# A change to a kernel

A Trainium2 kernel in raw Bass. Each change is traced through the code before it is run; then its result is given, and at the end why.

## The inputs

From the reference program:

~~~python
kernel_name = 'mk_rec_standalone_d1_rec_r8_1de338'
_drawn_inputs = setup_inputs
def setup_inputs(seed: int=0):
    np.random.seed(seed)
    _w = jnp.asarray
    def _rec_inputs():
        import jax
        import jax.numpy as jnp
        _rk = jax.random.key(seed)
        r_hist_items = -0.000161372 + 0.999968 * jax.random.normal(jax.random.fold_in(_rk, 1), (2048, 200, 128), jnp.float32)
        r_hist_mask = jax.random.bernoulli(jax.random.fold_in(_rk, 2), 0.5013, (2048, 200))
        r_hist_age_hours = jax.random.uniform(jax.random.fold_in(_rk, 3), (2048, 200), jnp.float32, 0.0, 168)
        r_hist_popularity = jax.random.uniform(jax.random.fold_in(_rk, 4), (2048, 200), jnp.float32, 0.0, 0.999999)
        return (r_hist_items, r_hist_mask, r_hist_age_hours, r_hist_popularity)
    r_hist_items, r_hist_mask, r_hist_age_hours, r_hist_popularity = _rec_inputs()
    def _L0_rec_setup():
        import jax, jax.numpy as jnp
        import numpy as np
        B, T, D = (512, 200, 128)
        K_SHORT = 5
        key = jax.random.key(seed)
        ks = jax.random.split(key, 8)
        hist_items = jax.random.normal(ks[0], (B, T, D), dtype=jnp.float32)
        hist_mask = jax.random.randint(ks[1], (B, T), 0, 2).astype(bool)
        hist_mask = hist_mask.at[:, 0].set(True)
        hist_age_hours = jax.random.uniform(ks[2], (B, T), dtype=jnp.float32) * 168.0
        hist_popularity = jax.random.uniform(ks[3], (B, T), dtype=jnp.float32)
        s = 1.0 / float(np.sqrt(D))
        Wq = jax.random.normal(ks[4], (D, D), dtype=jnp.float32) * s
        Wk = jax.random.normal(ks[5], (D, D), dtype=jnp.float32) * s
        Wv = jax.random.normal(ks[6], (D, D), dtype=jnp.float32) * s
        gate_w = jax.random.normal(ks[7], (1, 2), dtype=jnp.float32) * 0.5
        gate_b = jnp.zeros((1,), dtype=jnp.float32)
        ln_gamma = jnp.ones((D,), dtype=jnp.float32)
        ln_beta = jnp.zeros((D,), dtype=jnp.float32)
        decay_alpha = jnp.asarray(0.05, dtype=jnp.float32)
        return {'hist_items': hist_items, 'hist_mask': hist_mask, 'hist_age_hours': hist_age_hours, 'hist_popularity': hist_popularity, 'Wq': Wq, 'Wk': Wk, 'Wv': Wv, 'gate_w': gate_w, 'gate_b': gate_b, 'ln_gamma': ln_gamma, 'ln_beta': ln_beta, 'decay_alpha': decay_alpha}
    _L0_rec_all = _L0_rec_setup()
    _L0_rec_in = {k: v for k, v in _L0_rec_all.items() if k in ('Wq', 'Wk', 'Wv', 'gate_w', 'gate_b', 'ln_gamma', 'ln_beta', 'decay_alpha')}
    del _L0_rec_all
    return {'r_hist_items': r_hist_items, 'r_hist_mask': r_hist_mask, 'r_hist_age_hours': r_hist_age_hours, 'r_hist_popularity': r_hist_popularity, 'L0_rec_Wq': _L0_rec_in['Wq'], 'L0_rec_Wk': _L0_rec_in['Wk'], 'L0_rec_Wv': _L0_rec_in['Wv'], 'L0_rec_gate_w': _L0_rec_in['gate_w'], 'L0_rec_gate_b': _L0_rec_in['gate_b'], 'L0_rec_ln_gamma': _L0_rec_in['ln_gamma'], 'L0_rec_ln_beta': _L0_rec_in['ln_beta'], 'L0_rec_decay_alpha': _L0_rec_in['decay_alpha']}
def setup_inputs(seed=0):
    import zlib
    import numpy as np
    out = dict(_drawn_inputs(seed))
    spreads = {'L0_rec_ln_gamma': (1.0, 0.2), 'L0_rec_ln_beta': (0.0, 0.1)}
    factors = {'r_hist_popularity': 64.0, 'L0_rec_gate_w': 8.0}
    for name, (base, spread) in spreads.items():
        noise = np.random.default_rng([zlib.crc32(name.encode()), seed]).standard_normal(out[name].shape)
        drawn = base * np.exp(spread * noise) if base else spread * noise
        out[name] = jnp.asarray(drawn.astype(out[name].dtype))
    for name, factor in factors.items():
        out[name] = (out[name] * factor).astype(out[name].dtype)
    return out
~~~

## The kernel

This version passes the check below. Parts that the changes do not touch are left out, as marked.

~~~python
from contextlib import ExitStack
import concourse.bass as bass
from concourse import mybir
F32 = mybir.dt.float32
BF16 = mybir.dt.bfloat16
I32 = mybir.dt.int32
U8 = mybir.dt.uint8
ALU = mybir.AluOpType
ACT = mybir.ActivationFunctionType
AX_X = mybir.AxisListType.X
P = 128
USERS_PER_CHUNK = 16
CHUNKS = 4
PAIR = 2
STRIP = P // CHUNKS
GROUP = USERS_PER_CHUNK * CHUNKS
BLOCKS = P // USERS_PER_CHUNK
WINDOW = 5
X_SLOTS = 3
UNROLL = 6
TILE_RING = UNROLL // 2
FIRST_LOOP, LOOPS = 5, 4
MASKED = -1.0e30
HALVES = 2
SV = 13
SV_HALF = (SV + 1) // 2
class Step:
    def __init__(self, const, it=None, stride=UNROLL):
        self.const, self.it, self.stride = const, it, stride
    def __add__(self, n):
        return Step(self.const + n, self.it, self.stride)
    def __sub__(self, n):
        return self + -n
    def per(self, n):
        return Step(self.const // n, self.it, self.stride // n)
    def times(self, factor, plus=0):
        if self.it is None:
            return factor * self.const + plus
        return self.it * (factor * self.stride) + (factor * self.const + plus)
    def due(self, factor, plus=0):
        return self.it is not None or factor * self.const + plus > 0
    def inside(self, first, end):
        return self.it is not None or first <= self.const < end
def run_steps(eng, step, first, last):
    for i in range(first, FIRST_LOOP):
        step(Step(i))
    with eng.Fori(0, LOOPS) as it:
        for u in range(UNROLL):
            step(Step(FIRST_LOOP + u, it))
    for i in range(FIRST_LOOP + UNROLL * LOOPS, last + 1):
        step(Step(i))
def build(nc, items, mask, age, popularity, Wq, Wk, Wv, gate_w, gate_b, ln_gamma, ln_beta, decay_alpha, out):
    USERS, T, D = items.shape
    J = T // BLOCKS
    HALF = [0, (J + 1) // 2, J]
    GROUPS = USERS // GROUP
    TILES = USERS // P
    SP_ = J - SV
    SCALE = 1.0 / float(D) ** 0.5
    assert D == P and GROUPS >= FIRST_LOOP + UNROLL * LOOPS
    items_g = items.rearrange("(g c b) (t j) d -> g (b t) c (j d)", c=CHUNKS, b=USERS_PER_CHUNK, t=BLOCKS)
    rows = items.rearrange("u t d -> (u t) d")
# ... lines 63 to 67 left out
    with ctx:
        def sb(name, shape, dt=F32):
            return ctx.enter_context(nc.sbuf_tensor(name, shape, dt))
        def ps(name):
            return ctx.enter_context(nc.psum_tensor(name, [P, 512], F32))
        def sem(name):
            return ctx.enter_context(nc.semaphore(name))
# ... lines 75 to 104 left out
        row_base = sb("row_base", [P, 1])
        win_w = sb("win_w", [P, WINDOW])
        gate_win = [sb(f"gate_win{s}", [P, WINDOW]) for s in range(TILE_RING)]
        gate_long = [sb(f"gate_long{s}", [P, 1]) for s in range(TILE_RING)]
        row_idx = [sb(f"row_idx{s}", [P, 1], I32) for s in range(TILE_RING)]
        window = sb("window", [P, WINDOW, D])
        user = sb("user", [P, D])
        stats = sb("stats", [P, 6])
# ... lines 113 to 120 left out
        tiny = sb("tiny", [P, 2])
        qk = sb("qk", [P, D])
        wv_t = sb("wv_t", [P, D])
        gamma = sb("gamma", [P, D])
        beta = sb("beta", [P, D])
        gw = sb("gw", [P, 2])
        gb = sb("gb", [P, 1])
        alpha = sb("alpha", [P, 8])
        wq_sb, wk_sb, wv_sb = [products[0][:, n, :] for n in range(3)]
        sums_ps = [ps("sums_ps0"), ps("sums_ps1")]
        query_ps = [ps("query_ps0"), ps("query_ps1")]
        attn_ps = ps("attn_ps")
        turn_ps = ps("turn_ps")
        max_ps = ps("max_ps")
        val_ps = ps("val_ps")
        dens_ps = attn_ps[:, 0:PAIR * (D + 1)].rearrange("p (h w) -> p h w", h=PAIR)[:, :, D]
        mean_t_ps = turn_ps[:, 0:PAIR * USERS_PER_CHUNK]
        max_t_ps = max_ps[0:CHUNKS, 0:P]
        max_p_ps = max_ps[:, P:P + CHUNKS]
        attended_t_ps = val_ps[:, 0:P]
        long_ps = max_ps[:, P + CHUNKS:P + CHUNKS + D]
        x_loaded = [[sem(f"x_loaded{s}_{n}") for n in range(2 * HALVES)] for s in range(X_SLOTS)]
        x_free = sem("x_free")
        users_loaded = sem("users_loaded")
        consts_loaded = sem("consts_loaded")
        consts_built = sem("consts_built")
        consts_cast = sem("consts_cast")
        weights_ps = sem("weights_ps")
        weights_ready = sem("weights_ready")
        psum_cleared = sem("psum_cleared")
        alpha_v = sem("alpha_v")
        alpha_a = sem("alpha_a")
        mask_w_ready = sem("mask_w_ready")
        sums_ready = sem("sums_ready")
        sums_copied = sem("sums_copied")
        mean_turned = sem("mean_turned")
        mean_copied = sem("mean_copied")
        query_ready = sem("query_ready")
        query_copied = sem("query_copied")
        products_ready = sem("products_ready")
        scored_a = sem("scored_a")
# ... lines 162 to 208 left out
        def spread_count(k):
            return k.per(TILE_RING).times(16 * CHUNKS, 16 * CHUNKS)
        @block.sync
        def _(sp):
            def load_users(k):
                if k.due(2):
                    sp.wait_ge(ctx_sums, k.times(2))
                sp.sem_inc(held_sync, 1)
                if k.due(1):
                    sp.wait_ge(age_exp_ready, k.times(1))
                sp.sem_inc(held_sync, 1)
                at = k.times(1)
                sp.dma_start(mask_n[:, :], mask_t[at]).then_inc(users_loaded, 16)
                sp.dma_start(age_n[:, :], age_t[at]).then_inc(users_loaded, 16)
                sp.dma_start(pop_n[:, :], pop_t[at]).then_inc(users_loaded, 16)
            def load_rows(g, h):
                if g.due(2, h + 1 - 2 * X_SLOTS):
                    sp.wait_ge(x_free, g.times(2, h + 1 - 2 * X_SLOTS))
                sp.sem_inc(held_sync, 1)
                for q in range(HALVES):
                    sp.dma_start(x[g.const % X_SLOTS][:, PAIR * h:PAIR * (h + 1), HALF[q]:HALF[q + 1], :]
                                 .rearrange("p c j d -> p c (j d)"),
                                 items_g[g.times(1)][:, PAIR * h:PAIR * (h + 1), HALF[q] * D:HALF[q + 1] * D])\
                      .then_inc(x_loaded[g.const % X_SLOTS][HALVES * h + q], 16)
            def spread_logs(k, h):
                if h == 0:
                    sp.wait_ge(logs_summed, k.times(1, 1))
                    sp.sem_inc(held_sync, 1)
                    sp.wait_ge(scale_ready, k.times(1, 1))
                    sp.sem_inc(held_sync, 1)
                for c in range(CHUNKS):
                    first = (h * CHUNKS + c) * USERS_PER_CHUNK
                    sp.dma_start(logs_p[(2 * k.const + h) % UNROLL][:, c, :],
                                 logs_n[first:first + USERS_PER_CHUNK, :, :])\
                      .then_inc(logs_spread[k.const % TILE_RING][h], 16)
            def step(i):
                if i.const % 2 == 0 and i.inside(-2, GROUPS - 2):
                    load_users((i + 2).per(2))
                if i.inside(0, GROUPS):
                    load_rows(i, 0)
                if i.const % 2 == 1 and i.inside(-1, GROUPS - 1):
                    spread_logs((i + 1).per(2), 1)
                if i.inside(0, GROUPS):
                    load_rows(i, 1)
                if i.const % 2 == 0 and i.inside(-2, GROUPS - 2):
                    spread_logs((i + 2).per(2), 0)
            run_steps(sp, step, -2, GROUPS - 1)
        @block.gpsimd
        def _(pool):
            nc.gpsimd.memset(ident[:, :], 0.0).then_inc(consts_built, 1)
            nc.gpsimd.memset(pick[:, :, :], 0.0).then_inc(consts_built, 1)
            nc.gpsimd.memset(own[:, :], 1.0).then_inc(consts_built, 1)
            nc.gpsimd.memset(ones8[:, :], 1.0).then_inc(consts_built, 1)
            nc.gpsimd.memset(tiny[:, 0:1], 1e-12).then_inc(consts_built, 1)
            nc.gpsimd.memset(tiny[:, 1:2], 1e-5).then_inc(consts_built, 1)
            nc.gpsimd.iota(times_i, [[1, T]], base=0, channel_multiplier=0).then_inc(consts_built, 1)
            nc.gpsimd.iota(base_i[:, :], [[0, 1]], base=0, channel_multiplier=T).then_inc(consts_built, 1)
            pool.wait_ge(consts_built, 8)
            nc.gpsimd.affine_select(out=ident[:, :], in_=ident[:, :], compare_op=ALU.not_equal, fill=1.0, base=0,
                                    pattern=[[-1, P]], channel_multiplier=1).then_inc(consts_built, 1)
            nc.gpsimd.affine_select(out=own[:, :], in_=own[:, :], compare_op=ALU.is_ge, fill=0.0, base=0,
                                    pattern=[[-BLOCKS, USERS_PER_CHUNK]], channel_multiplier=1).then_inc(consts_built, 1)
# ... lines 271 to 277 left out
            nc.gpsimd.affine_select(out=own[:, :], in_=own[:, :], compare_op=ALU.is_ge, fill=0.0, base=BLOCKS - 1,
                                    pattern=[[BLOCKS, USERS_PER_CHUNK]], channel_multiplier=-1)\
                .then_inc(consts_built, 1)
            pool.wait_ge(weights_ps, 2)
            def multiply(g, c):
                pool.wait_ge(query_copied, g.times(2, c // PAIR + 1))
                if g.due(CHUNKS, c + 1 - 2):
                    pool.wait_ge(scored_a, g.times(CHUNKS, c + 1 - 2))
                nc.gpsimd.tensor_tensor(products[c % 2][:, :, :], x[g.const % X_SLOTS][:, c, SV:J, :],
                                        query_sb[c // PAIR][:, c % PAIR:c % PAIR + 1, :].to_broadcast([P, SP_, D]), ALU.mult)\
                    .then_inc(products_ready, 1)
            def mask_decay(k):
# ... lines 290 to 300 left out
            def sum_logs(k):
                pool.wait_ge(log_ready, k.times(1, 1))
                pool.wait_ge(penalty_ready, k.times(1, 1))
                nc.gpsimd.tensor_tensor(logs_n[:, :, 0:J], decay[:, :].rearrange("p (t j) -> p t j", t=BLOCKS),
                                        logs_n[:, :, 0:J], ALU.add)\
                    .then_inc(logs_summed, 1)
            def fetch_windows(k, first, end):
                if first == 0:
                    pool.wait_ge(row_idx_ready, k.times(1, 1))
                    if k.due(WINDOW + 1):
                        pool.wait_ge(short_sums, k.times(WINDOW + 1))
                    pool.sem_inc(held_gpsimd, 1)
                for w in range(first, end):
                    nc.gpsimd.indirect_dma_start(
                        out=window[:, w, :], out_offset=None, in_=rows[:, :],
                        in_offset=bass.IndirectOffsetOnAxis(ap=row_idx[k.const % TILE_RING][:, 0:1], axis=0),
                        element_offset=w * D).then_inc(window_loaded, 16)
            def step(i):
                even, odd = i.const % 2 == 0, i.const % 2 == 1
                fetch, kf = even and i.inside(4, GROUPS + 4), (i - 4).per(2)
                if even and i.inside(-2, GROUPS - 2):
                    sum_logs((i + 2).per(2))
                if (i - 1).inside(0, GROUPS):
                    multiply(i - 1, 2)
                if fetch:
                    fetch_windows(kf, 0, 2)
                if (i - 1).inside(0, GROUPS):
                    multiply(i - 1, 3)
                if fetch:
                    fetch_windows(kf, 2, 4)
                if i.inside(0, GROUPS):
                    multiply(i, 0)
                if odd and i.inside(-3, GROUPS - 3):
                    mask_decay((i + 3).per(2))
                if fetch:
                    fetch_windows(kf, 4, WINDOW)
                if i.inside(0, GROUPS):
                    multiply(i, 1)
            run_steps(pool, step, -3, GROUPS + 2)
        @block.scalar
        def _(act):
            nc.scalar.preload_act_table_set("natural_log_exp_and_others")
            act.dma_start(wq_sb, Wq).then_inc(consts_loaded, 16)
            act.dma_start(wk_sb, Wk).then_inc(consts_loaded, 16)
            act.dma_start(wv_sb, Wv).then_inc(consts_loaded, 16)
            act.dma_start(alpha[:, 0:1], decay_alpha.to_broadcast([P, 1])).then_inc(consts_loaded, 16)
            act.dma_start(gw[:, :], gate_w.to_broadcast([P, 2])).then_inc(consts_loaded, 16)
            act.dma_start(gb[:, :], gate_b.to_broadcast([P, 1])).then_inc(consts_loaded, 16)
            act.dma_start(gamma[:, :], ln_gamma.to_broadcast([P, D])).then_inc(consts_loaded, 16)
            act.dma_start(beta[:, :], ln_beta.to_broadcast([P, D])).then_inc(consts_loaded, 16)
            act.wait_ge(alpha_v, 2)
            nc.scalar.activation(alpha[:, 3:4], alpha[:, 2:3], ACT.Exp, scale=-1.0).then_inc(alpha_a, 1)
            act.wait_ge(alpha_a, 1)
            nc.scalar.activation(alpha[:, 4:5], alpha[:, 3:4], ACT.Ln, bias=1.0).then_inc(alpha_a, 1)
            act.wait_ge(alpha_v, 5)
            act.wait_ge(consts_built, 8)
            def exp_age(k):
                act.wait_ge(users_loaded, k.times(48, 48))
                if k.due(1):
                    act.wait_ge(logs_summed, k.times(1))
                nc.scalar.activation(decay[:, :], age_n[:, :], ACT.Exp, scale=alpha[:, 7:8]).then_inc(age_exp_ready, 1)
            def log_decay(k):
                act.wait_ge(decay_ready, k.times(1, 1))
                nc.scalar.activation(decay[:, :], decay[:, :], ACT.Ln, bias=tiny[:, 0:1]).then_inc(log_ready, 1)
            def exp_gate(k):
                act.wait_ge(gate_chain, k.times(5, 5))
                nc.scalar.activation(ez, abs_z, ACT.Exp, scale=-1.0).then_inc(gate_exp, 1)
            def sum_products(g, c, first, end):
                if first == 0:
                    act.wait_ge(products_ready, g.times(CHUNKS, c + 1))
                for j in range(first, end):
                    ins = nc.scalar.activation(products[c % 2][:, j, :], products[c % 2][:, j, :], ACT.Copy,
                                               accum_out=raw[g.const % 2][:, c, SV + j:SV + j + 1])
                if end == SP_:
                    ins.then_inc(scored_a, 1)
            def exponentials(g):
                act.wait_ge(shifted, g.times(1, 1))
                if g.due(1):
                    act.wait_ge(exp_sums_ready, g.times(1))
                if g.due(1):
                    act.wait_ge(attn_w_ready, g.times(1))
                nc.scalar.activation(exps[:, :, :], logits[:, :, :], ACT.Exp).then_inc(exps_ready, 1)
            def copy_attended(g):
                act.wait_ge(inv_den_ready, g.times(1, 1))
                if g.due(1):
                    act.wait_ge(attended_turned, g.times(1))
                for h in range(2):
                    ins = nc.scalar.activation(attended[:, h, :], attn_ps[:, (D + 1) * h:(D + 1) * h + D], ACT.Copy,
                                               scale=inv_den[:, h:h + 1])
                ins.then_inc(attended_ready, 1)
            def copy_attended_t(k):
                act.wait_ge(attended_turned, k.times(2, 2))
                if k.due(1):
                    act.wait_ge(long_ready, k.times(1))
                nc.scalar.activation(attended_t[:, :], attended_t_ps, ACT.Copy).then_inc(attended_copied, 1)
            def copy_sums(g, h):
                act.wait_ge(sums_ready, g.times(2, h + 1))
                if g.due(2, h):
                    act.wait_ge(mean_turned, g.times(2, h))
                nc.scalar.activation(sums_sb[:, :], sums_ps[h][:, 0:D], ACT.Copy).then_inc(sums_copied, 1)
            def copy_mean(g, h):
                act.wait_ge(mean_turned, g.times(2, h + 1))
                if g.due(2, h):
                    act.wait_ge(query_ready, g.times(2, h))
                nc.scalar.activation(mean_t[:, :, :], mean_t_ps.rearrange("p (b t) -> p b t", t=1)
                                     .to_broadcast([P, PAIR * USERS_PER_CHUNK, BLOCKS]), ACT.Copy)\
                    .then_inc(mean_copied, 1)
            def copy_query(g, h):
                if g.due(CHUNKS, PAIR * (h + 1) - CHUNKS):
                    act.wait_ge(products_ready, g.times(CHUNKS, PAIR * (h + 1) - CHUNKS))
                act.wait_ge(query_ready, g.times(2, h + 1))
                nc.scalar.activation(query_sb[h][:, :, :].rearrange("p c d -> p (c d)"), query_ps[h][:, 0:PAIR * D],
                                     ACT.Copy).then_inc(query_copied, 1)
            def inverse_deviation(k):
                act.wait_ge(stats_ready, k.times(2, 2))
                nc.scalar.activation(ln_var, mean_var1, ACT.Ln, bias=tiny[:, 1:2]).then_inc(ln_var_ready, 1)
                act.wait_ge(ln_var_ready, k.times(1, 1))
                nc.scalar.activation(rstd, ln_var, ACT.Exp, scale=-0.5).then_inc(rstd_ready, 1)
            def store(k):
                act.wait_ge(result_ready, k.times(1, 1))
                act.dma_start(out_t[k.times(1)], result[:, :]).then_inc(stored, 16)
            def step(i):
                even, odd = i.const % 2 == 0, i.const % 2 == 1
                load, behind = i.inside(0, GROUPS), (i - 1).inside(0, GROUPS)
                gates, kg = odd and i.inside(-1, GROUPS - 1), (i + 1).per(2)
                prepare, kp = odd and i.inside(-3, GROUPS - 3), (i + 3).per(2)
                finish, kf = odd and i.inside(5, GROUPS + 5), (i - 5).per(2)
                if even and i.inside(6, GROUPS + 6):
                    store((i - 6).per(2))
                if load:
                    copy_sums(i, 0)
                if behind:
                    sum_products(i - 1, 2, 0, 6)
                if load:
                    copy_mean(i, 0)
                if behind:
                    sum_products(i - 1, 2, 6, SP_)
                if load:
                    copy_query(i, 0)
                if even and i.inside(4, GROUPS + 4):
                    copy_attended_t((i - 4).per(2))
                if behind:
                    sum_products(i - 1, 3, 0, SP_)
                if gates:
                    exp_gate(kg)
                if finish:
                    inverse_deviation(kf)
                if prepare:
                    exp_age(kp)
                if load:
                    copy_sums(i, 1)
                    sum_products(i, 0, 0, 6)
                    copy_mean(i, 1)
                    sum_products(i, 0, 6, SP_)
                if prepare:
                    log_decay(kp)
                if load:
                    sum_products(i, 1, 0, 2)
                if behind:
                    exponentials(i - 1)
                if load:
                    copy_query(i, 1)
                    sum_products(i, 1, 2, SP_)
                if (i - 2).inside(0, GROUPS):
                    copy_attended(i - 2)
            run_steps(act, step, -3, GROUPS + 4)
            act.wait_ge(stored, 16 * TILES)
        @block.tensor
        def _(pe):
            pe.wait_ge(consts_loaded, 16 * 8)
            pe.wait_ge(consts_built, 13)
            pe.matmul(max_ps[:, 0:D], wq_sb, wk_sb, start=True, stop=True).then_inc(weights_ps, 1)
            pe.transpose(val_ps[:, 0:D], wv_sb, ident[:, :]).then_inc(weights_ps, 1)
            pe.wait_ge(weights_ready, 2)
            pe.wait_ge(psum_cleared, 4)
            def masked_sums(g, h, q):
                if q == 0:
                    pe.wait_ge(mask_w_ready, g.times(1, 1))
                    if g.due(2, h - 1):
                        pe.wait_ge(sums_copied, g.times(2, h - 1))
                pe.wait_ge(x_loaded[g.const % X_SLOTS][HALVES * h + q], g.per(X_SLOTS).times(16, 16))
                first, end = HALF[q], HALF[q + 1]
                for j in range(first, end):
                    for c in range(PAIR):
                        at = STRIP * (2 * c + j % 2)
# ... lines 486 to 490 left out
            def turn_sums(g, h):
                pe.wait_ge(sums_copied, g.times(2, h + 1))
                pe.matmul(mean_t_ps, sums_sb[:, :], pick[:, :, :].rearrange("p c b -> p (c b)"),
                          start=True, stop=True).then_inc(mean_turned, 1)
            def queries(g, h):
                pe.wait_ge(mean_copied, g.times(2, h + 1))
                if g.due(2 * CHUNKS, 2 * (PAIR * (h + 1) - CHUNKS)):
                    pe.wait_ge(scored_v, g.times(2 * CHUNKS, 2 * (PAIR * (h + 1) - CHUNKS)))
                for c in range(PAIR):
                    users = mean_t[:, USERS_PER_CHUNK * c:USERS_PER_CHUNK * (c + 1), :]
                    mm = pe.matmul(query_ps[h][:, D * c:D * (c + 1)], users.rearrange("p b t -> p (b t)"),
                                   qk[:, :], start=True, stop=True)
                mm.then_inc(query_ready, 1)
            def turn_maxes(g):
                pe.wait_ge(maxes_ready, g.times(1, 1))
                pe.transpose(max_t_ps, maxes[:, :], ident[:, :]).then_inc(maxes_turned, 1)
            def spread_gmax(g):
                pe.wait_ge(gmax_ready, g.times(2, 2))
                pe.matmul(max_p_ps, gmax_wide[:, :, :].rearrange("c b t -> c (b t)"),
                          ident[0:CHUNKS, 0:CHUNKS], start=True, stop=True).then_inc(gmax_spread, 1)
            def attention_sums(g, h, first, end):
                if h == 0 and first == 0:
                    pe.wait_ge(attn_w_ready, g.times(1, 1))
                    if g.due(1):
# ... lines 515 to 533 left out
            def turn_attended(g):
                pe.wait_ge(attended_ready, g.times(1, 1))
                if g.per(2).due(1):
                    pe.wait_ge(attended_copied, g.per(2).times(1))
                for h in range(2):
                    at = GROUP * (g.const % 2) + PAIR * USERS_PER_CHUNK * h
# ... lines 540 to 542 left out
            def project_values(k):
                pe.wait_ge(attended_copied, k.times(1, 1))
                pe.wait_ge(shifted, k.times(2, 4 if (k + 1).inside(0, TILES) else 2))
                pe.matmul(long_ps, attended_t[:, :], wv_t[:, :], start=True, stop=True).then_inc(long_ready, 1)
            def step(i):
                load, attend, g = i.inside(0, GROUPS), (i - 2).inside(0, GROUPS), i - 2
                if i.const % 2 == 1 and i.inside(5, GROUPS + 5):
                    project_values((i - 5).per(2))
                if load:
                    masked_sums(i, 0, 0)
                    masked_sums(i, 0, 1)
                if attend:
                    attention_sums(g, 0, 0, 8)
                if load:
                    turn_sums(i, 0)
                if attend:
                    attention_sums(g, 0, 8, J)
                if load:
                    queries(i, 0)
                if (i - 3).inside(0, GROUPS):
                    turn_attended(i - 3)
                if load:
                    masked_sums(i, 1, 0)
                    masked_sums(i, 1, 1)
                if attend:
                    attention_sums(g, 1, 0, 8)
                if load:
                    turn_sums(i, 1)
                if attend:
                    attention_sums(g, 1, 8, 16)
                if (i - 1).inside(0, GROUPS):
                    turn_maxes(i - 1)
                if attend:
                    attention_sums(g, 1, 16, J)
                    softmax_denominators(g)
                if (i - 1).inside(0, GROUPS):
                    spread_gmax(i - 1)
                if load:
                    queries(i, 1)
            run_steps(pe, step, 0, GROUPS + 3)
        @block.vector
        def _(dve):
            for bank in (sums_ps[0], sums_ps[1], attn_ps):
                nc.vector.memset(bank[:, :], 0.0).then_inc(psum_cleared, 1)
            dve.wait_ge(psum_cleared, 3)
            nc.vector.memset(dens_ps, 1.0).then_inc(psum_cleared, 1)
            dve.wait_ge(consts_built, 8)
            nc.vector.tensor_copy(times[:, :], times_i).then_inc(consts_cast, 1)
            nc.vector.tensor_copy(row_base[:, :], base_i[:, :]).then_inc(consts_cast, 1)
            dve.wait_ge(consts_loaded, 16 * 8)
            nc.vector.tensor_scalar(alpha[:, 1:2], alpha[:, 0:1], -1.0, None, ALU.mult).then_inc(alpha_v, 1)
            dve.wait_ge(alpha_v, 1)
            nc.vector.tensor_tensor(alpha[:, 2:3], alpha[:, 0:1], alpha[:, 1:2], ALU.max).then_inc(alpha_v, 1)
            nc.vector.tensor_scalar(alpha[:, 5:6], alpha[:, 0:1], 0.0, None, ALU.max).then_inc(alpha_v, 1)
            dve.wait_ge(alpha_v, 3)
            dve.wait_ge(alpha_a, 2)
            nc.vector.tensor_tensor(alpha[:, 6:7], alpha[:, 5:6], alpha[:, 4:5], ALU.add).then_inc(alpha_v, 1)
            dve.wait_ge(alpha_v, 4)
            nc.vector.tensor_scalar(alpha[:, 7:8], alpha[:, 6:7], 1e-6, -1.0, ALU.add, ALU.mult).then_inc(alpha_v, 1)
            dve.wait_ge(weights_ps, 2)
            nc.vector.tensor_copy(qk[:, :], max_ps[:, 0:D]).then_inc(weights_ready, 1)
            nc.vector.tensor_copy(wv_t[:, :], val_ps[:, 0:D]).then_inc(weights_ready, 1)
            dve.wait_ge(consts_cast, 2)
            def build_mask_weights(g):
                k = g.per(2)
                dve.wait_ge(logs_spread[k.const % TILE_RING][g.const % 2], spread_count(k))
                if g.due(2, -2):
                    dve.wait_ge(sums_ready, g.times(2, -2))
                logs = logs_p[g.const % UNROLL]
                for c in range(CHUNKS):
                    w = nc.vector.scalar_tensor_tensor(
                        out=mask_w[g.const % 2][:, c, :, :],
                        in0=logs[:, c, 0:J].rearrange("p (j b) -> p j b", b=1).to_broadcast([P, J, USERS_PER_CHUNK]),
                        scalar=MASKED / 2,
                        in1=own[:, :].rearrange("p (j b) -> p j b", j=1).to_broadcast([P, J, USERS_PER_CHUNK]),
                        op0=ALU.is_gt, op1=ALU.mult)
                w.then_inc(mask_w_ready, 1)
            def score(g, c, first, end):
                h = c // PAIR
                if first == 0 and c % PAIR == 0:
                    dve.wait_ge(query_copied, g.times(2, h + 1))
                for j in range(first, end):
                    if j in (0, SV_HALF):
                        if g.due(2 * CHUNKS, 2 * c - 1 + (j > 0)):
                            dve.wait_ge(scored_v, g.times(2 * CHUNKS, 2 * c - 1 + (j > 0)))
                    ins = nc.vector.tensor_tensor_reduce(
                        unused_v[:, j, :], x[g.const % X_SLOTS][:, c, j, :], query_ps[h][:, D * (c % PAIR):D * (c % PAIR + 1)],
                        1.0, 0.0, ALU.mult, ALU.add, raw[g.const % 2][:, c, j:j + 1])
                    if j in (SV_HALF - 1, SV - 1):
                        ins.then_inc(scored_v, 1)
            def scale_logits(g):
# ... lines 634 to 638 left out
                nc.vector.tensor_tensor(logits[:, :, :], raw[g.const % 2][:, :, :],
                                        logs[:, :, J:J + 1].to_broadcast([P, CHUNKS, J]), ALU.mult)\
                    .then_inc(logits_scaled, 1)
            def add_logs(g):
                dve.wait_ge(logits_scaled, g.times(1, 1))
                nc.vector.tensor_tensor(logits[:, :, :], logits[:, :, :], logs_p[g.const % UNROLL][:, :, 0:J], ALU.add)\
                    .then_inc(logits_ready, 1)
            def partition_maxes(g):
                dve.wait_ge(logits_ready, g.times(1, 1))
                nc.vector.tensor_reduce(maxes[:, :], logits[:, :, :], AX_X, ALU.max).then_inc(maxes_ready, 1)
            def user_maxes(g):
                dve.wait_ge(maxes_turned, g.times(1, 1))
                nc.vector.tensor_reduce(gmax[:, :], max_t_ps.rearrange("c (b t) -> c b t", t=BLOCKS), AX_X, ALU.max)\
                    .then_inc(gmax_ready, 1)
            def widen_maxes(g):
                dve.wait_ge(gmax_ready, g.times(2, 1))
                nc.vector.tensor_copy(gmax_wide[:, :, :], gmax[:, :].rearrange("c (b t) -> c b t", t=1)
                                      .to_broadcast([CHUNKS, USERS_PER_CHUNK, BLOCKS])).then_inc(gmax_ready, 1)
            def shift(g):
                dve.wait_ge(gmax_spread, g.times(1, 1))
                nc.vector.tensor_tensor(logits[:, :, :], logits[:, :, :],
                                        max_p_ps.rearrange("p (c j) -> p c j", j=1).to_broadcast([P, CHUNKS, J]),
                                        ALU.subtract).then_inc(shifted, 1)
            def build_attention_weights(g):
                dve.wait_ge(exps_ready, g.times(1, 1))
                if g.due(2):
                    dve.wait_ge(x_free, g.times(2))
                nc.vector.tensor_tensor(
                    attn_w[:, :, :, :].rearrange("p c j b -> p (c j) b"),
                    exps[:, :, :].rearrange("p c (j b) -> p (c j) b", b=1).to_broadcast([P, CHUNKS * J, USERS_PER_CHUNK]),
                    own[:, :].rearrange("p (j b) -> p j b", j=1).to_broadcast([P, CHUNKS * J, USERS_PER_CHUNK]),
                    ALU.mult).then_inc(attn_w_ready, 1)
                if g.due(1):
                    dve.wait_ge(attn_sums_ready, g.times(1))
                nc.vector.tensor_reduce(exp_sums[:, :], exps[:, :, :], AX_X, ALU.add).then_inc(exp_sums_ready, 1)
            def invert_denominators(g):
                dve.wait_ge(attn_sums_ready, g.times(1, 1))
                if g.due(1):
                    dve.wait_ge(attended_ready, g.times(1))
                nc.vector.reciprocal(inv_den[:, :], dens_ps).then_inc(inv_den_ready, 1)
            def count_masks(k):
                dve.wait_ge(users_loaded, k.times(48, 48))
                if k.due(1):
                    dve.wait_ge(decay_ready, k.times(1))
                if k.due(1):
                    dve.wait_ge(penalty_ready, k.times(1))
                nc.vector.tensor_scalar(maskf[:, :], mask_n[:, :], 1.0, None, ALU.mult, ALU.add, accum_out=cnt)\
                    .then_inc(maskf_ready, 1)
            def start_scale(k):
                dve.wait_ge(maskf_ready, k.times(1, 1))
                nc.vector.tensor_scalar(cnt_eps, cnt, 1e-6, None, ALU.add).then_inc(scale_chain, 1)
            def invert_scale(k):
                dve.wait_ge(scale_chain, k.times(2, 1))
                nc.vector.reciprocal(inv_eps, cnt_eps).then_inc(scale_chain, 1)
            def place_scale(k):
                dve.wait_ge(scale_chain, k.times(2, 2))
                kk = k - 1
                if kk.inside(0, TILES):
                    dve.wait_ge(logs_spread[kk.const % TILE_RING][0], spread_count(kk))
                    dve.wait_ge(logs_spread[kk.const % TILE_RING][1], spread_count(kk))
                nc.vector.tensor_scalar(logs_n[:, :, J], ones8[:, :], inv_eps, SCALE, ALU.mult, ALU.mult)\
                    .then_inc(scale_ready, 1)
            def bound_counts(k):
                dve.wait_ge(maskf_ready, k.times(1, 1))
                nc.vector.tensor_scalar(cnt1, cnt, 1.0, None, ALU.max).then_inc(user_counts, 1)
                nc.vector.tensor_scalar(cnt_min, cnt, 1.0, None, ALU.min).then_inc(user_counts, 1)
            def invert_counts(k):
                dve.wait_ge(user_counts, k.times(2, 2))
                nc.vector.tensor_scalar(denom, cnt1, float(WINDOW), None, ALU.min).then_inc(user_derived, 1)
                nc.vector.reciprocal(inv_min, cnt_min).then_inc(user_derived, 1)
                nc.vector.tensor_scalar(below[:, :], times[:, :], cnt1, None, ALU.is_lt).then_inc(user_windows, 1)
            def place_windows(k):
                dve.wait_ge(user_derived, k.times(2, 2))
                nc.vector.tensor_tensor(start, cnt1, denom, ALU.subtract).then_inc(user_windows, 1)
                nc.vector.reciprocal(inv_denom, denom).then_inc(user_windows, 1)
            def window_weights(k):
                dve.wait_ge(user_windows, k.times(4, 3))
                if k.due(1):
                    dve.wait_ge(row_base_moved, k.times(1))
                if k.due(16 * WINDOW, 16 * WINDOW * (1 - TILE_RING)):
                    dve.wait_ge(window_loaded, k.times(16 * WINDOW, 16 * WINDOW * (1 - TILE_RING)))
                nc.vector.tensor_tensor(row_idx[k.const % TILE_RING][:, :], start, row_base[:, :], ALU.add)\
                    .then_inc(row_idx_ready, 1)
                nc.vector.tensor_scalar(win_w[:, :], times[:, 0:WINDOW], denom, inv_denom, ALU.is_lt, ALU.mult)\
                    .then_inc(user_windows, 1)
                nc.vector.scalar_tensor_tensor(out=below[:, :], in0=times[:, :], scalar=start, in1=below[:, :],
                                               op0=ALU.is_ge, op1=ALU.mult).then_inc(lastk_ready, 1)
            def window_sums(k):
                dve.wait_ge(row_idx_ready, k.times(1, 1))
                nc.vector.tensor_scalar(row_base[:, :], row_base[:, :], float(P * T), None, ALU.add)\
                    .then_inc(row_base_moved, 1)
                dve.wait_ge(lastk_ready, k.times(1, 1))
# ... lines 731 to 735 left out
            def gate_logit_pop(k):
                dve.wait_ge(ctx_sums, k.times(2, 2))
                nc.vector.tensor_scalar(z1, pop_sum, gw[:, 0:1], None, ALU.mult).then_inc(gate_chain, 1)
            def gate_logit_age(k):
                dve.wait_ge(gate_chain, k.times(5, 1))
                nc.vector.scalar_tensor_tensor(out=z2, in0=age_sum, scalar=gw[:, 1:2], in1=z1, op0=ALU.mult,
                                               op1=ALU.add).then_inc(gate_chain, 1)
            def gate_logit(k):
                dve.wait_ge(gate_chain, k.times(5, 2))
                nc.vector.tensor_scalar(z, z2, inv_denom, gb[:, 0:1], ALU.mult, ALU.add).then_inc(gate_chain, 1)
            def gate_magnitude(k):
                dve.wait_ge(gate_chain, k.times(5, 3))
                nc.vector.scalar_tensor_tensor(out=abs_z, in0=z, scalar=-1.0, in1=z, op0=ALU.mult, op1=ALU.max)\
                    .then_inc(gate_chain, 1)
                nc.vector.tensor_scalar(positive, z, 0.0, None, ALU.is_ge).then_inc(gate_chain, 1)
            def gate_denominator(k):
                dve.wait_ge(gate_exp, k.times(1, 1))
                nc.vector.tensor_scalar(e1, ez, 1.0, None, ALU.add).then_inc(gate_tail, 1)
            def gate_large(k):
                dve.wait_ge(gate_tail, k.times(6, 1))
                nc.vector.reciprocal(large, e1).then_inc(gate_tail, 1)
            def gate_small(k):
                dve.wait_ge(gate_tail, k.times(6, 2))
                nc.vector.tensor_tensor(small, ez, large, ALU.mult).then_inc(gate_tail, 1)
            def gate_gap(k):
                dve.wait_ge(gate_tail, k.times(6, 3))
                nc.vector.tensor_tensor(gap, large, small, ALU.subtract).then_inc(gate_tail, 1)
            def gate_value(k):
                dve.wait_ge(gate_tail, k.times(6, 4))
                nc.vector.scalar_tensor_tensor(out=gate, in0=gap, scalar=positive, in1=small, op0=ALU.mult,
                                               op1=ALU.add).then_inc(gate_tail, 1)
            def gate_rest(k):
                dve.wait_ge(gate_tail, k.times(6, 5))
                nc.vector.tensor_scalar(omg, gate, -1.0, 1.0, ALU.mult, ALU.add).then_inc(gate_tail, 1)
            def gate_weights(k):
                dve.wait_ge(user_windows, k.times(4, 4))
                nc.vector.tensor_scalar(gate_win[k.const % TILE_RING][:, :], win_w[:, :], gate, None, ALU.mult)\
                    .then_inc(gates_ready, 1)
                dve.wait_ge(gate_tail, k.times(6, 6))
                nc.vector.tensor_tensor(gate_long[k.const % TILE_RING][:, :], omg, inv_min, ALU.mult)\
                    .then_inc(gates_ready, 1)
            def short_term(k, w):
                if w == 0:
                    dve.wait_ge(window_loaded, k.times(16 * WINDOW, 16 * WINDOW))
                    dve.wait_ge(gates_ready, k.times(2, 2))
                    nc.vector.tensor_scalar(user[:, :], window[:, 0, :], gate_win[k.const % TILE_RING][:, 0:1], None,
                                            ALU.mult).then_inc(short_sums, 1)
                else:
                    dve.wait_ge(short_sums, k.times(WINDOW + 1, w))
                    nc.vector.scalar_tensor_tensor(out=user[:, :], in0=window[:, w, :],
                                                   scalar=gate_win[k.const % TILE_RING][:, w:w + 1], in1=user[:, :],
                                                   op0=ALU.mult, op1=ALU.add).then_inc(short_sums, 1)
            def add_long_term(k):
                dve.wait_ge(long_ready, k.times(1, 1))
                dve.wait_ge(short_sums, k.times(WINDOW + 1, WINDOW))
                nc.vector.scalar_tensor_tensor(out=user[:, :], in0=long_ps, scalar=gate_long[k.const % TILE_RING][:, 0:1],
                                               in1=user[:, :], op0=ALU.mult, op1=ALU.add).then_inc(short_sums, 1)
            def measure(k):
                dve.wait_ge(short_sums, k.times(WINDOW + 1, WINDOW + 1))
                nc.vector.bn_stats(stats[:, :], user[:, :]).then_inc(stats_ready, 1)
            def measure_all(k):
                dve.wait_ge(stats_ready, k.times(2, 1))
                dve.sem_inc(held_vector, 1)
                nc.vector.bn_aggr(mean_var, stats[:, :]).then_inc(stats_ready, 1)
            def normalise(k):
                dve.wait_ge(rstd_ready, k.times(1, 1))
                if k.due(16):
                    dve.wait_ge(stored, k.times(16))
                nc.vector.tensor_scalar(result[:, :], user[:, :], mean_var0, rstd, ALU.subtract, ALU.mult)\
                    .then_inc(normed_ready, 1)
            def scale_normed(k):
                dve.wait_ge(normed_ready, k.times(2, 1))
                nc.vector.tensor_tensor(result[:, :], result[:, :], gamma[:, :], ALU.mult).then_inc(normed_ready, 1)
            def add_beta(k):
                dve.wait_ge(normed_ready, k.times(2, 2))
                nc.vector.tensor_tensor(result[:, :], result[:, :], beta[:, :], ALU.add).then_inc(result_ready, 1)
            def step(i):
                g, d, odd = i - 1, i - 1, i.const % 2 == 1
                behind, ahead = g.inside(0, GROUPS), i.inside(0, GROUPS)
                logs, kl = not odd and i.inside(-2, GROUPS - 2), (i + 2).per(2)
                prepare, kp = odd and i.inside(-3, GROUPS - 3), (i + 3).per(2)
                gates, kg = odd and i.inside(-1, GROUPS - 1), (i + 1).per(2)
                finish, kf = odd and i.inside(5, GROUPS + 5), (i - 5).per(2)
                def part(c, first, end):
                    if c >= PAIR and behind:
                        score(g, c, first, end)
                    if c < PAIR and ahead:
                        score(i, c, first, end)
                part(2, 0, 2)
                if logs:
                    bound_counts(kl)
                if gates:
                    window_weights(kg)
                part(2, 2, 5)
                if gates:
                    window_sums(kg)
                if logs:
                    invert_counts(kl)
                if finish:
                    short_term(kf, 0)
                part(2, 5, 8)
                if logs:
                    place_windows(kl)
                if finish:
                    short_term(kf, 1)
                part(2, 8, 11)
                if finish:
                    short_term(kf, 2)
                part(2, 11, SV)
                part(3, 0, 2)
                if finish:
                    short_term(kf, 3)
                part(3, 2, 5)
                if gates:
                    gate_logit_pop(kg)
                if finish:
                    short_term(kf, 4)
                part(3, 5, 8)
                if gates:
                    gate_logit_age(kg)
                if finish:
                    add_long_term(kf)
                part(3, 8, 11)
                if gates:
                    gate_logit(kg)
                if finish:
                    measure(kf)
                part(3, 11, SV)
                if gates:
                    gate_magnitude(kg)
                if finish:
                    measure_all(kf)
                if prepare:
                    count_masks(kp)
                part(0, 0, 2)
                if (i + 1).inside(0, GROUPS):
                    build_mask_weights(i + 1)
                if prepare:
                    start_scale(kp)
                part(0, 2, 5)
                if prepare:
                    invert_scale(kp)
                if behind:
                    scale_logits(d)
                part(0, 5, 7)
                if prepare:
                    place_scale(kp)
                if behind:
                    add_logs(d)
                part(0, 7, 9)
                if behind:
                    partition_maxes(d)
                if finish:
                    normalise(kf)
                part(0, 9, SV)
                if behind:
                    user_maxes(d)
                if finish:
                    scale_normed(kf)
                if gates:
                    gate_denominator(kg)
# ... lines 897 to 899 left out
                if finish:
                    add_beta(kf)
                if gates:
                    gate_large(kg)
# ... lines 904 to 923 left out
                part(1, 11, SV)
            run_steps(dve, step, -3, GROUPS + 3)
_INS = ["r_hist_items", "r_hist_mask", "r_hist_age_hours", "r_hist_popularity", "L0_rec_Wq", "L0_rec_Wk",
        "L0_rec_Wv", "L0_rec_gate_w", "L0_rec_gate_b", "L0_rec_ln_gamma", "L0_rec_ln_beta", "L0_rec_decay_alpha"]
def kernel(**inputs):
# ... lines 929 to 933 left out
    for name in _INS:
# ... lines 935 to 938 left out
        args.append(nc.dram_tensor(f"in_{name}_dram", a.shape, mybir.dt.from_np(a.dtype), kind="ExternalInput").ap())
    users, _, dims = inputs["r_hist_items"].shape
    out = nc.dram_tensor("out_0_dram", (users, dims), F32, kind="ExternalOutput").ap()
# ... lines 942 to 945 left out
~~~

## The check

Each version is built for the chip and then run in the instruction-level simulator with its race detector on. The run must end, and the outputs must be finite and agree with the reference within bounds. A version can fail by a data race, a semaphore race, a deadlock, NaN or inf, wrong values, a read of memory that it has not written, or a refusal by the build. The simulator fills memory that was never written with NaN and refuses most reads of bytes that still belong to an earlier tile.

## Change 1, to the kernel above

~~~diff
--- before.py
+++ after.py
@@ -143,6 +143,7 @@
         x_free = sem("x_free")
         users_loaded = sem("users_loaded")
         consts_loaded = sem("consts_loaded")
+        alpha_loaded = sem("alpha_loaded")
         consts_built = sem("consts_built")
         consts_cast = sem("consts_cast")
         weights_ps = sem("weights_ps")
@@ -242,17 +243,20 @@
                                  logs_n[first:first + USERS_PER_CHUNK, :, :])\
                       .then_inc(logs_spread[k.const % TILE_RING][h], 16)
             def step(i):
-                if i.const % 2 == 0 and i.inside(-2, GROUPS - 2):
-                    load_users((i + 2).per(2))
-                if i.inside(0, GROUPS):
-                    load_rows(i, 0)
-                if i.const % 2 == 1 and i.inside(-1, GROUPS - 1):
+                even, odd = i.const % 2 == 0, i.const % 2 == 1
+                if even and i.inside(-2, GROUPS - 2):
+                    spread_logs((i + 2).per(2), 0)
+                if i.inside(0, GROUPS - 1):
+                    load_rows(i + 1, 0)
+                if odd and i.inside(-1, GROUPS - 1):
                     spread_logs((i + 1).per(2), 1)
-                if i.inside(0, GROUPS):
-                    load_rows(i, 1)
-                if i.const % 2 == 0 and i.inside(-2, GROUPS - 2):
-                    spread_logs((i + 2).per(2), 0)
-            run_steps(sp, step, -2, GROUPS - 1)
+                if i.inside(-1, GROUPS - 1):
+                    load_rows(i + 1, 1)
+                if odd and i.inside(-1, GROUPS - 3):
+                    load_users((i + 3).per(2))
+            load_users(Step(0))
+            load_rows(Step(0), 0)
+            run_steps(sp, step, -2, GROUPS - 2)
         @block.gpsimd
         def _(pool):
             nc.gpsimd.memset(ident[:, :], 0.0).then_inc(consts_built, 1)
@@ -317,7 +321,7 @@
                         element_offset=w * D).then_inc(window_loaded, 16)
             def step(i):
                 even, odd = i.const % 2 == 0, i.const % 2 == 1
-                fetch, kf = even and i.inside(4, GROUPS + 4), (i - 4).per(2)
+                fetch, kf = even and i.inside(4, GROUPS), (i - 4).per(2)
                 if even and i.inside(-2, GROUPS - 2):
                     sum_logs((i + 2).per(2))
                 if (i - 1).inside(0, GROUPS):
@@ -336,14 +340,16 @@
                     fetch_windows(kf, 4, WINDOW)
                 if i.inside(0, GROUPS):
                     multiply(i, 1)
+                if even and not fetch and i.inside(4, GROUPS + 4):
+                    fetch_windows(kf, 0, WINDOW)
             run_steps(pool, step, -3, GROUPS + 2)
         @block.scalar
         def _(act):
             nc.scalar.preload_act_table_set("natural_log_exp_and_others")
+            act.dma_start(alpha[:, 0:1], decay_alpha.to_broadcast([P, 1])).then_inc(alpha_loaded, 16)
             act.dma_start(wq_sb, Wq).then_inc(consts_loaded, 16)
             act.dma_start(wk_sb, Wk).then_inc(consts_loaded, 16)
             act.dma_start(wv_sb, Wv).then_inc(consts_loaded, 16)
-            act.dma_start(alpha[:, 0:1], decay_alpha.to_broadcast([P, 1])).then_inc(consts_loaded, 16)
             act.dma_start(gw[:, :], gate_w.to_broadcast([P, 2])).then_inc(consts_loaded, 16)
             act.dma_start(gb[:, :], gate_b.to_broadcast([P, 1])).then_inc(consts_loaded, 16)
             act.dma_start(gamma[:, :], ln_gamma.to_broadcast([P, D])).then_inc(consts_loaded, 16)
@@ -467,7 +473,7 @@
             act.wait_ge(stored, 16 * TILES)
         @block.tensor
         def _(pe):
-            pe.wait_ge(consts_loaded, 16 * 8)
+            pe.wait_ge(consts_loaded, 16 * 7)
             pe.wait_ge(consts_built, 13)
             pe.matmul(max_ps[:, 0:D], wq_sb, wk_sb, start=True, stop=True).then_inc(weights_ps, 1)
             pe.transpose(val_ps[:, 0:D], wv_sb, ident[:, :]).then_inc(weights_ps, 1)
@@ -589,7 +595,7 @@
             dve.wait_ge(consts_built, 8)
             nc.vector.tensor_copy(times[:, :], times_i).then_inc(consts_cast, 1)
             nc.vector.tensor_copy(row_base[:, :], base_i[:, :]).then_inc(consts_cast, 1)
-            dve.wait_ge(consts_loaded, 16 * 8)
+            dve.wait_ge(alpha_loaded, 16)
             nc.vector.tensor_scalar(alpha[:, 1:2], alpha[:, 0:1], -1.0, None, ALU.mult).then_inc(alpha_v, 1)
             dve.wait_ge(alpha_v, 1)
             nc.vector.tensor_tensor(alpha[:, 2:3], alpha[:, 0:1], alpha[:, 1:2], ALU.max).then_inc(alpha_v, 1)
@@ -599,9 +605,6 @@
             nc.vector.tensor_tensor(alpha[:, 6:7], alpha[:, 5:6], alpha[:, 4:5], ALU.add).then_inc(alpha_v, 1)
             dve.wait_ge(alpha_v, 4)
             nc.vector.tensor_scalar(alpha[:, 7:8], alpha[:, 6:7], 1e-6, -1.0, ALU.add, ALU.mult).then_inc(alpha_v, 1)
-            dve.wait_ge(weights_ps, 2)
-            nc.vector.tensor_copy(qk[:, :], max_ps[:, 0:D]).then_inc(weights_ready, 1)
-            nc.vector.tensor_copy(wv_t[:, :], val_ps[:, 0:D]).then_inc(weights_ready, 1)
             dve.wait_ge(consts_cast, 2)
             def build_mask_weights(g):
                 k = g.per(2)
@@ -676,6 +679,11 @@
                 if g.due(1):
                     dve.wait_ge(attended_ready, g.times(1))
                 nc.vector.reciprocal(inv_den[:, :], dens_ps).then_inc(inv_den_ready, 1)
+            def copy_weights():
+                dve.wait_ge(consts_loaded, 16 * 7)
+                dve.wait_ge(weights_ps, 2)
+                nc.vector.tensor_copy(qk[:, :], max_ps[:, 0:D]).then_inc(weights_ready, 1)
+                nc.vector.tensor_copy(wv_t[:, :], val_ps[:, 0:D]).then_inc(weights_ready, 1)
             def count_masks(k):
                 dve.wait_ge(users_loaded, k.times(48, 48))
                 if k.due(1):
@@ -821,6 +829,8 @@
                         score(g, c, first, end)
                     if c < PAIR and ahead:
                         score(i, c, first, end)
+                if i.it is None and i.const == -2:
+                    copy_weights()
                 part(2, 0, 2)
                 if logs:
                     bound_counts(kl)
@@ -865,11 +875,11 @@
                     gate_magnitude(kg)
                 if finish:
                     measure_all(kf)
+                if (i + 1).inside(0, GROUPS):
+                    build_mask_weights(i + 1)
                 if prepare:
                     count_masks(kp)
                 part(0, 0, 2)
-                if (i + 1).inside(0, GROUPS):
-                    build_mask_weights(i + 1)
                 if prepare:
                     start_scale(kp)
                 part(0, 2, 5)
~~~

### Trace

**Step 1. The hunks, in order.**
- New semaphore `alpha_loaded`.
- Sync queue: `load_users(Step(0))` and `load_rows(Step(0), 0)` go ahead of the loop. In `step`, the order becomes `spread_logs(.,0)`, `load_rows(i+1,0)`, `spread_logs(.,1)`, `load_rows(i+1,1)`, `load_users((i+3)/2)`. The range becomes -2 to GROUPS-2. Touches x, mask_n, age_n, pop_n, logs_p, `x_free`, `users_loaded`.
- GpSimd: the fetch spread is limited to i < GROUPS, and later fetches are issued whole at the end of the step.
- ACT queue: the alpha load goes first, on `alpha_loaded`.
- PE: `consts_loaded` threshold 16*7.
- DVE prologue: waits on `alpha_loaded`; the qk and wv_t copies leave the prologue.
- DVE: `copy_weights()` is defined, with waits of 16*7 and `weights_ps` 2, and called in step -2.
- DVE: `build_mask_weights(i+1)` moves ahead of `count_masks` and `part(0,0,2)`.

**Step 2. Constant loads.** Seven DMAs remain on `consts_loaded` (wq, wk, wv, gw, gb, gamma, beta), so 112 is the full count. `alpha_loaded` has one DMA, and 16 is its full count. The Trainium skill, page "DMA: Bandwidth & Descriptors", says only the full increment means the data has landed, and both waits ask for exactly that. alpha[:,0:1] is read on DVE after `dve.wait_ge(alpha_loaded, 16)`. gw, gb, gamma and beta are read on DVE only in steps from -1 on, after `copy_weights` has waited for 112. Closed.

**Step 3. copy_weights.** Does anything need qk or wv_t earlier, or overwrite max_ps or val_ps? PE waits `weights_ready` 2 before any step, so `queries` and `transpose` traffic into max_ps comes later. DVE step -3 needs only `users_loaded` 48, from `load_users(Step(0))`, which has no wait in front of it. PE's two opening matmuls need 112 and `consts_built` 13, neither of which depends on DVE step -2. wq_sb, wk_sb and wv_sb alias products[0]; GpSimd keeps `pool.wait_ge(weights_ps, 2)` ahead of its multiplies. No cycle here.

**Step 4. Index ranges on the sync queue.** GROUPS = 2048/64 = 32, TILES = 16.
- `load_rows(.,0)`: g=0 ahead of the loop, then i=0..30 gives g=1..31.
- `load_rows(.,1)`: i=-1..30 gives g=0..31.
- `load_users`: k=0 ahead, then odd i=-1..27 gives k=1..15.
- `spread_logs`: half 0 at i=-2..28, half 1 at i=-1..29, each k=0..15.

In the loop i+1 has constants 6 to 11 and stride 6, so the slot `g.const % 3` stays right. Every transfer is issued once, in bounds.

**Step 5. GpSimd tail.** At i=32 and 34, kf is 14 and 15; `fetch_windows(kf, 0, WINDOW)` has first == 0, so the waits on `row_idx_ready` and `short_sums` are issued. For even i from 4 to 30 the former split stays. Five DMAs per tile remain. `multiply(31, 2)` and `(31, 3)` precede the whole fetch at i=32. Nothing lost.

**Step 6. build_mask_weights moved up.** At odd DVE step i=2k-1 it needs logs_spread half 0 of tile k, issued at sync step 2k-2. At even step 2k it needs half 1 of tile k, issued after `load_rows(2k,0)`, which waits x_free 4k-5, that is half 0 of group 2k-3, used by PE in step 2k-1. PE completes that half without DVE step 2k. The move itself holds.

**Step 7. Does the later load_users close a cycle?** At sync step i=2k-3 the queue now runs `load_rows(2k-2, 1)` and then `load_users(k)`. The former order put `load_users(k)` ahead of both row loads of group 2k-2. Waits on the sync queue block everything behind them in program order.

Small trips: `load_users(1)` follows `load_rows(0,1)` and `load_users(2)` follows `load_rows(2,1)`, whose threshold is 4+2-6 = 0, so `g.due` is false and no wait is issued. `load_users(2)` waits `ctx_sums` 4 and `age_exp_ready` 2, from DVE step 1's `window_sums(1)` and ACT step -1; DVE's `count_masks(2)` comes after that `window_sums` in step 1. These trips pass.

**Step 8. k=3, sync step i=3.** `load_rows(4, 1)`: `sp.wait_ge(x_free, 2*4+2-6)`, so x_free ≥ 4. `load_users(3)` is behind it.

What raises x_free to 4? The increment is in unprinted lines of `attention_sums`. Its meaning is fixed by the printed waits: `build_attention_weights(g)` waits `x_free` 2g before overwriting attn_w, and `load_rows` overwrites the slot of group g-3 at 2(g-3)+h+1. So 4 stands for both halves of group 1 having been consumed, to j = J-1 = 24.

PE consumes group 1 in step 3 (`g = i - 2`), and the tail of its second half is `attention_sums(g, 1, 16, J)`. Printed ahead of it in the same step is `turn_maxes(i - 1)`, that is `pe.wait_ge(maxes_ready, 3)` for group 2.

**Step 9. What gives maxes_ready 3?** `partition_maxes(d)` on DVE with d = i-1 = 2, in DVE step 3, after `part(0, 7, 9)`. Earlier in that same DVE step stands `count_masks(kp)`, kp = (3+3)/2 = 3, with `dve.wait_ge(users_loaded, k.times(48, 48))` = 192. After `load_users(0)`, `(1)` and `(2)` the semaphore stands at 144. The remaining 48 come from `load_users(3)` alone.

The ring is complete: sync waits x_free 4 before issuing `load_users(3)`; PE waits maxes_ready 3 before finishing group 1; DVE waits users_loaded 192 before producing those maxes. All three queues are in program order, so no schedule escapes.

**Step 10. Check against the former order.** There `load_users(3)` came right after `load_rows(3,1)`, waiting x_free 2. That is group 0, finished in PE step 2, behind `turn_maxes(1)`, which needs DVE step 2 only. DVE step 2 is even and has no `count_masks`. That order had no ring; one group of slack was lost by the change.

**Step 11. Weighing.** The hidden lines could loosen this only if x_free reached 4 before the last nine j columns of group 1 were read, which would contradict the slot reuse it guards. The other hunks hold on the printed lines. No race is found on the way to step 3. The forecast is a hang at PE, DVE and sync step 3, certain on every schedule.

Verdict before the run: it deadlocks (chance of passing: 4 in 100).

### Result

The version deadlocked.

~~~text
DeadlockException: Deadlock detected!
simulate(): machine quiescent with 40 timeline(s) still parked — deadlock:
  Core 0: SP waits for PE, PE waits for ACT, ACT waits for SP.
  The program has branches, so an instruction said to be still to come may never run.
  Core 0: SP is stuck at I-138 (EventSemaphore, just before kernel.py:230): x_free (Sem112) is 3 and must be >= 4. PE I-3016 (Matmult, kernel.py:526) would add 1
~~~

## Trying a fix

Steps 8 and 9 found it: SP holds at `x_free` 3 of 4, ahead of `load_users(3)`. The reported ring goes through ACT: `exp_age(3)` needs `users_loaded` 192 before `copy_sums(3, 1)`, which `turn_sums(3, 1)` awaits. `load_users(k)` must precede group 2k-2's row loads.

~~~diff
--- before.py
+++ after.py
@@ -247,4 +247,6 @@
                 if even and i.inside(-2, GROUPS - 2):
                     spread_logs((i + 2).per(2), 0)
+                if odd and i.inside(-1, GROUPS - 3):
+                    load_users((i + 3).per(2))
                 if i.inside(0, GROUPS - 1):
                     load_rows(i + 1, 0)
@@ -253,6 +255,4 @@
                 if i.inside(-1, GROUPS - 1):
                     load_rows(i + 1, 1)
-                if odd and i.inside(-1, GROUPS - 3):
-                    load_users((i + 3).per(2))
             load_users(Step(0))
             load_rows(Step(0), 0)
~~~

Tile 3 now loads behind `load_rows(3, 1)`, whose threshold is 2, so `exp_age(3)` and `count_masks(3)` can run. Its own waits need only `window_sums(2)`, ahead of `count_masks(3)`, and `exp_age(2)`. The new risk is `spread_logs(2, 1)` behind it: `place_scale(3)` needs that spread, but comes after `window_sums(2)`, and `x_free` 3 was reached already. Counts and buffer guards are unchanged; an unprinted wait is the remaining risk. Chance of passing: 88 in 100.

The patched version passed the check.

The run confirms that moving `load_users` ahead cures the ring (the patched version was not run on a chip). "must precede group 2k-2's row loads" is too strong: the ring needs only `load_rows(2k-2, 1)` behind it. The top of the step also puts `load_rows(2k-2, 0)` and `spread_logs(k-1, 1)` behind the waits of `load_users(k)`. That `window_sums(2)` satisfies the `ctx_sums` wait rests on left-out lines. No hunk was tested alone.

## Why change 1 failed

The rule comes from the code: each queue stops at a wait in program order, so a load inherits every wait queued ahead of it. Before the change, `load_users(k)` stood ahead of both row loads of group 2k-2, and the last `x_free` threshold in front of it was one that PE met a step earlier.

A chip would hang too (not run): the Trainium skill's page "Debugging Trainium Hangs" lists unsatisfiable semaphore waits as a cause.

The trace in hindsight. Steps 7 to 9 decided it, and the message confirms the `x_free` wait of step 8. The trace followed the DVE leg through `turn_maxes(2)`. That ring is real in the code, but PE parks earlier, at `turn_sums(3, 1)`, through ACT's `exp_age(3)`, a leg the trace never visited. Step 8 inferred the `x_free` increment, which lies in left-out lines; the message supports it by naming a PE Matmult that would add 1. The patched version passed with the remaining hunks in place, so together they hold under this check.

To carry over. When loads are reordered on one in-order DMA queue, compute the threshold of every wait now standing ahead of each moved load, and follow each consumer of that load on every engine to see whether it precedes the work that meets the threshold.
